# A change to a kernel

A Trainium2 kernel in raw Bass for eight cores. Each change is traced through the code before it is run; then its result is given, and at the end why.

## The inputs

From the reference program:

~~~python
kernel_name = 'mk_sandwich_d1_jaxref_1024_6cb6ac'
def setup_inputs(seed: int = 0):
    np.random.seed(seed)
    _w = jnp.asarray
    def _L0_attn_setup():
        import jax, jax.numpy as jnp
        import numpy as np
        EMB, HEADS, HIDDEN = (1024, 16, 64)
        BS, N = (2, 2048)
        key = jax.random.key(seed)
        ks = jax.random.split(key, 7)
        s_in = 1.0 / np.sqrt(EMB)
        s_u = 1.0 / np.sqrt(HEADS * HIDDEN)
        return {'x': jax.random.normal(ks[0], (BS, N, EMB), dtype=jnp.float32), 'w_q': jax.random.uniform(ks[1], (EMB, HEADS * HIDDEN), jnp.float32, -s_in, s_in), 'w_k': jax.random.uniform(ks[2], (EMB, HEADS * HIDDEN), jnp.float32, -s_in, s_in), 'w_v': jax.random.uniform(ks[3], (EMB, HEADS * HIDDEN), jnp.float32, -s_in, s_in), 'w_u': jax.random.uniform(ks[4], (HEADS * HIDDEN, EMB), jnp.float32, -s_u, s_u), 'b_u': jax.random.uniform(ks[5], (EMB,), jnp.float32, -s_u, s_u)}
    _L0_attn_in = _L0_attn_setup()
    def _L0_ffn_setup():
        import jax, jax.numpy as jnp
        import numpy as np
        from jax import lax
        T, B, I, M, O = (256, 64, 1024, 1024, 1024)
        def _xavier(key, shape):
            fan_out, fan_in = shape
            limit = float(np.sqrt(6.0 / (fan_in + fan_out)))
            return jax.random.uniform(key, shape, jnp.float32, -limit, limit)
        key = jax.random.key(seed)
        ks = jax.random.split(key, 9)
        x = jax.random.normal(ks[0], (T, B, I), jnp.float32)
        return {'x': x, 'wf': _xavier(ks[1], (M, I)), 'uf': _xavier(ks[2], (M, M)), 'bf': jnp.zeros((M,), jnp.float32), 'wi': _xavier(ks[3], (M, I)), 'ui': _xavier(ks[4], (M, M)), 'bi': jnp.zeros((M,), jnp.float32), 'wc': _xavier(ks[5], (M, I)), 'uc': _xavier(ks[6], (M, M)), 'bc': jnp.zeros((M,), jnp.float32), 'wo': _xavier(ks[7], (O, I)), 'uo': _xavier(ks[8], (O, M)), 'bo': jnp.zeros((O,), jnp.float32), 'in_c': jnp.zeros((M,), jnp.float32)}
    _L0_ffn_in = _L0_ffn_setup()
    _d = {
        "L0_attn_x": _L0_attn_in["x"],
        "L0_attn_w_q": _L0_attn_in["w_q"],
        "L0_attn_w_k": _L0_attn_in["w_k"],
        "L0_attn_w_v": _L0_attn_in["w_v"],
        "L0_attn_w_u": _L0_attn_in["w_u"],
        "L0_attn_b_u": _L0_attn_in["b_u"],
        "L0_ffn_wf": _L0_ffn_in["wf"],
        "L0_ffn_uf": _L0_ffn_in["uf"],
        "L0_ffn_bf": _L0_ffn_in["bf"],
        "L0_ffn_wi": _L0_ffn_in["wi"],
        "L0_ffn_ui": _L0_ffn_in["ui"],
        "L0_ffn_bi": _L0_ffn_in["bi"],
        "L0_ffn_wc": _L0_ffn_in["wc"],
        "L0_ffn_uc": _L0_ffn_in["uc"],
        "L0_ffn_bc": _L0_ffn_in["bc"],
        "L0_ffn_wo": _L0_ffn_in["wo"],
        "L0_ffn_uo": _L0_ffn_in["uo"],
        "L0_ffn_bo": _L0_ffn_in["bo"],
        "L0_ffn_in_c": _L0_ffn_in["in_c"],
    }
    _x0 = _d["L0_attn_x"]
    _d["L0_attn_x"] = jax.random.normal(jax.random.fold_in(jax.random.key(seed), 1), (16, 2048, 1024), dtype=_x0.dtype)
    del _x0
    return _d
~~~

## The kernel

This version passes the check below. Parts that the changes do not touch are left out, as marked.

~~~python
import math
import numpy as np
import ml_dtypes
import concourse.bass as bass
import concourse.mybir as mybir
from concourse.bass_utils import run_bass_kernel_spmd
F32 = mybir.dt.float32
BF16 = mybir.dt.bfloat16
I32 = mybir.dt.int32
AF = mybir.ActivationFunctionType
ALU = mybir.AluOpType
NCORES = 8
SEQ = 2048
D = 1024
NB = 16
NT = 16
# ... lines 17 to 20 left out
KVS = 64 * NB
LAG = 2
NZ = 16 * NB
NEX = 3
U0 = KVS - 16
UGAP = 10
UPRE = 3
END = U0 + UGAP * UPRE + 6
NU = 2 * NT
# ... lines 30 to 37 left out
FFN = ("wu", "wf", "wi", "wc", "uf", "ui", "uc", "uo", "wo")
def sub3(a, off, d1, d2):
    return bass.AP(a.tensor, a.offset + off, [[a.ap[0][0], a.ap[0][1]], d1, d2])
def sub4(a, off, d1, d2, d3):
    return bass.AP(a.tensor, a.offset + off, [[a.ap[0][0], a.ap[0][1]], d1, d2, d3])
def build_program():
# ... lines 44 to 55 left out
    bu_d = din("bu", [1, D])
# ... lines 57 to 59 left out
    bo_d = din("bo", [1, D])
# ... lines 61 to 63 left out
    ffnb = {n: dint(n + "_b", [128, 8192], BF16) for n in FFN}
# ... lines 65 to 68 left out
    def at(name, cols, dt, off=None, parts=128):
        size = cols * (2 if dt == BF16 else 4)
        if off is None:
            off = top[0]
            top[0] += (size + 31) // 32 * 32
        return nc.alloc_sbuf_tensor_at(name, [parts, cols], dt, offset=off, align_bytes=32).ap()
# ... lines 75 to 103 left out
    xs = [at(f"xs{i}", 1024, F32) for i in range(4)]
    o_lnb = here()
    lnb = [at(f"lnb{i}", 1024, BF16) for i in range(4)]
    identb = at("identb", 128, BF16)
    ones1 = at("ones1", 128, BF16)
# ... lines 109 to 114 stand in the diff
    sd = [at(f"sd{i}", 16, F32) for i in range(3)]
# ... lines 116 to 133 left out
    W = {"wu": at("wu_sb", 8192, BF16, o_b0),
# ... lines 135 to 155 left out
    bu_row = at("bu_row", 1024, BF16, o_pad)
    bo_row = at("bo_row", 1024, BF16, o_qx)
# ... lines 158 to 161 left out
    with ctx:
        E = ctx.enter_context
        def sem(name):
            return E(nc.semaphore(name))
        PA = E(nc.psum_tensor("PA", [128, 2048], F32)).ap()
        PB = E(nc.psum_tensor("PB", [128, 2048], F32)).ap()
        PT = [PA[:, 0:1024], PA[:, 1024:2048], PB[:, 0:1024], PB[:, 1024:2048]]
        SP2 = [PA[:, 0:512], PA[:, 512:1024]]
        T0 = [PB[:, 512 * i:512 * (i + 1)].bitcast(BF16) for i in range(2)]
        TO = PB[:, 1536:2048].bitcast(BF16)
        TL = [PA[:, 1024:1536].bitcast(BF16), PB[:, 1024:1536].bitcast(BF16)]
        KP = [PA[:, 1024:1536], PA[:, 1536:2048]]
        VP = [PB[:, 1024:1536], PB[:, 1536:2048]]
# ... lines 175 to 177 left out
        def done(u, g, j):
            return 14 * u + 7 * g + j + 1
        ALLP = 14 * 64
        def tform(gamma, f):
            return tf[:, 6144 * (gamma % 3) + 2048 * f:6144 * (gamma % 3) + 2048 * (f + 1)]
# ... lines 183 to 192 left out
        def vdest(u, g, half, par):
            return sub4(va[u % 2], 260 * (8 * g + par) + 130 * half, [520, 4], [65, 2], [1, 64])
        def v4(a):
            return sub4(a, 0, [128, 4], [64, 2], [1, 64])
        def k3(a):
            return sub3(a, 0, [128, 4], [1, 128])
        s_setup = sem("s_setup")
        s_small = sem("s_small")
        s_brow = sem("s_brow")
        s_wst = sem("s_wst")
        s_wc = sem("s_wc")
        s_wcq = [sem(f"s_wcq{u}") for u in range(4)]
        s_ws0 = sem("s_ws0")
        s_ws = sem("s_ws")
        s_wq = sem("s_wq")
        s_cf = {n: sem("s_cf_" + n) for n in FFN}
# ... lines 209 to 219 left out
        s_st = sem("s_st")
        s_rs = sem("s_rs")
        s_ap = sem("s_ap")
        s_q = sem("s_q")
        s_qe = sem("s_qe")
        s_w = [sem(f"s_w{j}") for j in range(7)]
        s_k = sem("s_k")
        s_v = sem("s_v")
# ... lines 228 to 230 left out
        s_kc = {(h, p): sem(f"s_kc{h}{p}") for h in range(2) for p in range(2)}
        s_vs0 = sem("s_vs0")
        s_vs1 = sem("s_vs1")
        s_vt0 = sem("s_vt0")
# ... lines 235 to 240 stand in the diff
        s_msk = sem("s_msk")
# ... lines 242 to 244 left out
        s_wl = {n: sem("s_wl_" + n) for n in FFN}
# ... lines 246 to 259 left out
        s_l2e = sem("s_l2e")
# ... lines 261 to 281 left out
        def _(sp):
            def load_x(z):
                if z >= 3:
                    sp.wait_ge(s_ap if z < 19 else s_st, z - 2)
                b, j = divmod(z, 16)
                sp.dma_start(out=xs[z % 3], in_=xg[b, 128 * j:128 * (j + 1), :]
                             ).then_inc(s_x[z % 3], 16)
# ... lines 289 to 311 left out
            def store_rq(b):
                sp.wait_ge(s_rs, 4 * b + 4)
                if b >= 1:
                    sp.wait_ge(s_rq[(b - 1) % 2], 16 * ((b - 1) // 2 + 1))
                sp.dma_start(out=bass.AP(qrow.tensor, qrow.offset,
                                         [[qrow.ap[0][0], 1], [16, 16], [1, 16]]),
                             in_=r8[b % 3][0:16, :]).then_inc(s_qr, 16)
# ... lines 319 to 326 left out
            def store_w(u):
                if u == 0:
                    sp.wait_ge(s_ws0, 1)
                    sp.wait_ge(s_wcq[0], 16)
                    sp.dma_start(out=wscr[0], in_=wb).then_inc(s_wst, 16)
                else:
                    sp.wait_ge(s_ws, 4 * u)
                    sp.dma_start(out=wscr[u][:, 0:7168], in_=w2).then_inc(s_wst, 16)
            def load_w(u, j):
                sp.wait_ge(s_v, done(u - 1, 1, j))
                sp.wait_ge(s_wst, 16 * min(u + 1, 4))
                sp.dma_start(out=wb[:, 1024 * j:1024 * (j + 1)],
                             in_=wscr[u % 4][:, 1024 * j:1024 * (j + 1)]).then_inc(s_w[j], 16)
# ... lines 340 to 349 left out
            def load_ffn(name):
                sp.wait_ge(s_cf[name], 64)
                for h in range(2):
                    sp.dma_start(out=W[name][:, 4096 * h:4096 * (h + 1)],
                                 in_=ffnb[name][:, 4096 * h:4096 * (h + 1)]
                                 ).then_inc(s_wl[name], 16)
# ... lines 356 to 395 left out
            for z in range(3, 6):
                load_x(z)
            for G in range(END + 16):
                A, i = G - 16, G % 16
                a = A // 16
                u = G // 16 + 1
                if G < 17:
                    load_x(6 + G)
                if G == 10:
                    load_xt(16)
                if 11 <= G < 15:
                    store_mean(5 + G)
                if 12 <= G < 16:
                    load_mean(4 + G)
                if G % 64 == 1 and G < KVS:
                    if G > 1:
                        store_rq(G // 64)
                if G % 64 == 2 and G > 2 and G < KVS:
                    load_rq(G // 64)
                if G == 12:
                    store_rq(0)
                if G == 13:
# ... lines 418 to 424 left out
                if G >= 20 and z < NZ:
                    if G % 4 == 0:
                        store_mean(z)
                    if G % 4 == 1:
                        if z + 3 < NZ:
# ... lines 430 to 436 stand in the diff
                if u < 64:
                    if i == 9:
                        load_w(u, 0)
                    if i >= 11:
                        load_w(u, i - 10)
                if i == 0 and 1 <= u - 1 < 64:
                    load_w(u - 1, 6)
# ... lines 444 to 446 left out
                if G == 64 * 15 + 3:
                    sp.wait_ge(s_v, 14 * 60)
                    sp.wait_ge(s_q, 60)
                    load_ffn("wu")
                    load_ffn("wf")
                if A == U0 - 8:
                    sp.wait_ge(s_ap, NZ)
                    load_ofr(0)
                    load_ofr(1)
                if A == U0 + 1:
# ... lines 457 to 468 stand in the diff
                        u_stores(w - 1)
# ... lines 470 to 505 left out
        def _(gp):
# ... lines 507 to 513 left out
            def chained():
                gp.wait_ge(s_pl, npl[0])
            def cast_w(u):
                dst = wb if u == 0 else w2
                if u > 0:
                    gp.wait_ge(s_wst, 16 * u)
                for d0, d1, c0 in ((0, 2048, 0), (4096, 5120, 2048), (6144, 7168, 3072)):
                    gp.dma_start(out=dst[:, d0:d1], in_=wkv_d[u][:, c0:c0 + d1 - d0]
                                 ).then_inc(s_wc, 16)
                gp.dma_start(out=wb[:, 7168:9216] if u == 0 else wscr[u][:, 7168:9216],
                             in_=wq_d[u]).then_inc(s_wcq[u], 16)
            def weight_forms(u):
                A11, A12, S2, S1, S3, S4, A22 = (w2[:, 1024 * j:1024 * (j + 1)] for j in range(7))
                gp.wait_ge(s_wc, 48 * (u + 1))
                gp.tensor_tensor(S1, S3, A22, ALU.add).then_inc(s_ws, 1)
                gp.wait_ge(s_ws, 4 * u - 3)
                gp.tensor_tensor(S2, S1, A11, ALU.subtract).then_inc(s_ws, 1)
                gp.tensor_tensor(S3, A11, S3, ALU.subtract).then_inc(s_ws, 1)
                gp.wait_ge(s_ws, 4 * u - 2)
                gp.tensor_tensor(S4, A12, S2, ALU.subtract).then_inc(s_ws, 1)
            def pair_forms(b, p):
                e, o = EO[b % 2]
                g = p // 4
                gamma = 2 * b + g
                if b == 0:
                    gp.wait_ge(s_e0, 2 * p + 2)
                elif g == 1:
                    gp.wait_ge(s_v, done(4 * b - 1, 0, 6))
                elif b >= 2:
                    gp.wait_ge(s_v, done(4 * b - 5, 1, 6))
                else:
                    gp.wait_ge(s_wst, 64)
                b11 = sub3(e, 128 * p, [1024, 4], [1, 128])
                b21 = sub3(e, 4096 + 128 * p, [1024, 4], [1, 128])
                b12 = sub3(o, 128 * p, [1024, 4], [1, 128])
                b22 = sub3(o, 4096 + 128 * p, [1024, 4], [1, 128])
                t1, t2, t4 = (sub3(tform(gamma, f), 128 * (p % 4), [512, 4], [1, 128])
                              for f in range(3))
                chained()
                if b > 0:
                    gp.wait_ge(s_ap, 16 * b + 2 * p + 2)
                chain(gp.tensor_copy(sub3(qx[b % 2], 16 * p, [128, 4], [1, 16]),
                                     sub3(o, 128 * p, [1024, 4], [1, 16])))
                chain(gp.tensor_tensor(t1, b12, b11, ALU.subtract))
                chained()
                chain(gp.tensor_tensor(b12, b22, b12, ALU.subtract))
                chained()
                chain(gp.tensor_tensor(t2, b12, b11, ALU.add))
                chained()
                gp.tensor_tensor(t4, b21, t2, ALU.subtract).then_inc(s_tp, 1)
# ... lines 564 to 571 left out
            for i in range(NEX):
# ... lines 573 to 583 stand in the diff
                gp.wait_ge(s_xt[k], 16 * ((z - 16) // 3 + 1))
                gp.wait_ge(s_bc[z % 4], 16 * ((z - 16) // 4 + 1))
                if b >= 2:
                    gp.wait_ge(s_v, done(4 * b - 5, 1, 6))
                    gp.wait_ge(s_q, 4 * (b - 1))
                x3 = sub3(xt[k], 0, [128, 8], [1, 128])
                gp.tensor_tensor(sub3(EO[b % 2][j % 2], 128 * (j // 2), [1024, 8], [1, 128]), x3,
                                 sub3(bc[z % 4], 0, [0, 8], [1, 128]), ALU.subtract
                                 ).then_inc(s_ap, 1)
            def apply_l2(w):
# ... lines 594 to 596 left out
                gp.tensor_scalar(l2b[w % 2], x1t[w % 2], lrs[w % 2][:, 0:1],
                                 lnmr[w % 2][:, 0:1], ALU.mult, ALU.add).then_inc(s_l2a, 1)
            for z in range(10):
                apply_rows(z)
            for G in range(END + 16):
                A, i = G - 16, G % 16
                if G < 6:
                    apply_rows(10 + G)
                if G in (1, 3, 5, 7):
                    pair_forms(0, 4 + G // 2)
                if G == 1:
                    cast_w(1)
                if G == 6:
# ... lines 610 to 627 left out
                if 1 < b <= NB and q == 4:
                    pair_forms(b - 1, 7)
                k = 2 * ((G // 16 - 6) // 3) + (G // 16 - 6) % 3
                if i == 12 and 6 <= G // 16 < 60 and (G // 16 - 6) % 3 != 2 and k < 4 * len(FFN):
                    name, h = FFN[k // 4], k % 4
                    gp.dma_start(out=ffnb[name][:, 2048 * h:2048 * (h + 1)],
# ... lines 634 to 641 stand in the diff
                    if 1 <= w <= UPRE and r == 4:
                        apply_l2(w - 1)
            for t in range(NT):
                for m in range(8):
                    w = UPRE + 2 * t + (m >= 5)
# ... lines 647 to 656 left out
        def _(ve):
# ... lines 658 to 663 left out
            def ln_first(z):
                ve.wait_ge(s_x[z % 3], 16 * (z // 3 + 1))
                chain(ve.bn_stats(bnb[z % 4][:, 0:6], xs[z % 3][:, 0:512]))
            def ln_second(z):
                chain(ve.bn_stats(bnb[z % 4][:, 6:12], xs[z % 3][:, 512:1024]))
            def ln_mean(z):
# ... lines 670 to 675 stand in the diff
                chain(ve.tensor_tensor(S1, S3, A22, ALU.add))
                chained()
                chain(ve.tensor_tensor(S2, S1, A11, ALU.subtract))
                chain(ve.tensor_tensor(S3, A11, S3, ALU.subtract))
                chained()
                ve.tensor_tensor(S4, A12, S2, ALU.subtract).then_inc(s_ws0, 1)
            def pair_forms(p):
                e, o = EO[0]
                ve.wait_ge(s_e0, 2 * p + 2)
                b11 = sub3(e, 128 * p, [1024, 4], [1, 128])
                b21 = sub3(e, 4096 + 128 * p, [1024, 4], [1, 128])
                b12 = sub3(o, 128 * p, [1024, 4], [1, 128])
                b22 = sub3(o, 4096 + 128 * p, [1024, 4], [1, 128])
                t1, t2, t4 = (sub3(tform(0, f), 128 * p, [512, 4], [1, 128]) for f in range(3))
                chain(ve.tensor_copy(sub3(qx[0], 16 * p, [128, 4], [1, 16]),
                                     sub3(o, 128 * p, [1024, 4], [1, 16])))
                chain(ve.tensor_tensor(t1, b12, b11, ALU.subtract))
                chained()
                chain(ve.tensor_tensor(b12, b22, b12, ALU.subtract))
                chained()
                chain(ve.tensor_tensor(t2, b12, b11, ALU.add))
                chained()
                ve.tensor_tensor(t4, b21, t2, ALU.subtract).then_inc(s_tp0, 1)
# ... lines 699 to 705 left out
            def evac_q(u):
                b = u // 4
                ve.wait_ge(s_q, u + 1)
                ve.wait_ge(s_rq[b % 2], 16 * (b // 2 + 1))
                if u == 0:
                    ve.wait_ge(s_setup, SETUP)
# ... lines 712 to 718 stand in the diff
            def full_stats(src, bn, dst):
# ... lines 720 to 802 left out
            def ln_all(z):
                ln_first(z)
                ln_second(z)
                ln_mean(z)
            def mask(A):
# ... lines 808 to 811 left out
                ve.tensor_tensor(diag, diag, sub3(mtab, 48 - zc, [64, 4], [1, 16 + zc]),
# ... lines 813 to 819 stand in the diff
                    ve.tensor_tensor(kdest(u, g, 0, 0), k3(yb), k3(ks), ALU.add
                                     ).then_inc(s_kc[0, 0], 1)
                if j == 4:
                    ve.wait_ge(s_kt0, gamma + 1)
                    ve.wait_ge(s_k, done(u, g, 4))
                    ve.tensor_tensor(kdest(u, g, 1, 1), k3(x), k3(ks), ALU.add
                                     ).then_inc(s_kc[1, 1], 1)
                if j == 5:
                    ve.wait_ge(s_ks1, gamma + 1)
                    ve.wait_ge(s_k, done(u, g, 5))
                    ve.tensor_tensor(kdest(u, g, 0, 1), k3(yb), k3(ks1), ALU.add
# ... lines 831 to 837 stand in the diff
                    ve.tensor_tensor(vdest(u, g, 0, 0), v4(yb), v4(vs), ALU.add
                                     ).then_inc(s_vc[0, 0], 1)
                if j == 4:
                    ve.wait_ge(s_vt0, gamma + 1)
                    ve.wait_ge(s_v, done(u, g, 4))
                    ve.tensor_tensor(vdest(u, g, 1, 1), v4(x), v4(vs), ALU.add
                                     ).then_inc(s_vc[1, 1], 1)
                if j == 5:
                    ve.wait_ge(s_vs1, gamma + 1)
# ... lines 847 to 858 stand in the diff
                if G == 16:
                    ve.wait_ge(s_small, 48)
                if 0 <= a < 64 and i == LAG + 8:
# ... lines 862 to 866 left out
                if G < KVS:
# ... lines 868 to 871 left out
                    for g, j, kv in STEP_PRODUCTS[i]:
                        if kv == "k":
                            read_k(G // 16, g, j)
# ... lines 875 to 882 stand in the diff
                    if r == 0:
# ... lines 884 to 953 left out
        def _(sc):
# ... lines 955 to 974 left out
            def evac_t0(z):
                sc.wait_ge(s_t0, z + 1)
                sc.copy(sub3(EO[0][z % 2], 128 * (z // 2), [1024, 8], [1, 128]),
                        sub3(T0[z % 2], 0, [128, 8], [1, 128])).then_inc(s_e0, 1)
# ... lines 979 to 987 left out
            def evac_l2(w):
# ... lines 989 to 993 left out
                elif t < 2:
                    sc.wait_ge(s_av, U0)
# ... lines 996 to 1002 stand in the diff
                sc.wait_ge(s_act, nact[0])
# ... lines 1004 to 1019 left out
            def shift_x(w):
                p = w % 2
                sc.wait_ge(s_xm[p], 16 * (w // 2 + 1))
                sc.wait_ge(s_urs, w + 1)
# ... lines 1024 to 1030 stand in the diff
                if j == 2:
                    sc.wait_ge(s_k, done(u, g, 2))
                    sc.copy(ks1, x).then_inc(s_ks1, 1)
                if j == 3:
                    sc.wait_ge(s_k, done(u, g, 3))
                    sc.copy(ks, yb).then_inc(s_kt0, 1)
                if j == 6:
# ... lines 1038 to 1044 stand in the diff
                if j == 2:
                    sc.wait_ge(s_v, done(u, g, 2))
                    sc.copy(vs1, x).then_inc(s_vs1, 1)
# ... lines 1048 to 1065 stand in the diff
                if 0 <= A < KVS:
# ... lines 1067 to 1078 left out
                                      scale=r8[A // 64 % 3][:, i:i + 1]).then_inc(s_exp, 1)
# ... lines 1080 to 1098 stand in the diff
                    if w < UPRE and r == 0:
                        evac_of(w)
                    if w < UPRE and r == 7:
                        u_rs(w)
                    if w < UPRE and r == 8:
# ... lines 1104 to 1110 stand in the diff
                for m in range(8):
                    n = 8 * t + m
# ... lines 1113 to 1119 stand in the diff
                    if m == 0 and w < NU:
                        evac_of(w)
                    if m == 4 and w + 1 < NU:
# ... lines 1123 to 1143 left out
        def _(te):
# ... lines 1145 to 1165 left out
            def av(A):
                a, i = divmod(A, 16)
                vs = 16 * i
                te.wait_ge(s_msk, A + 1)
                if i == 0:
                    te.wait_ge(s_sd, 2 * (a // 4) + min(a % 4, 1) + 1)
                if i % 8 < 2:
                    for half in range(2):
                        te.wait_ge(s_vc[half, i % 2], 2 * a + i // 8 + 1)
                for blk in range(i // 8, 2):
                    if i == 0 and a > 0:
                        te.wait_ge(s_nrm, 2 * a - 1 + blk)
                    for hq in range(4):
                        q0 = 256 * hq + 128 * blk
                        mm = te.matmul(PB[:, 512 * blk + 65 * hq:512 * blk + 65 * (hq + 1)],
                                       ex[A % NEX][:, q0:q0 + 128],
                                       va[a % 2][:, 260 * i + 65 * hq:260 * i + 65 * (hq + 1)],
                                       start=(i == 0 and hq == 0), stop=(i == 7 + 8 * blk),
                                       skip_group_check=True)
                mm.then_inc(s_av, 1)
            def operands(u, g, j, kv):
                b, n = divmod(u, 4)
                if g == 0:
                    if u > 0:
                        te.wait_ge(s_w[j], 16 * u)
                    elif j == 0:
                        te.wait_ge(s_wc, 48)
                    elif j == 2:
                        te.wait_ge(s_ws0, 1)
                if n == 0 and kv == "k":
                    if j == 0:
                        te.wait_ge(s_ap if b else s_e0, 16 * b + 8 * g + 8)
                    if j == 2 and b + g == 0:
                        te.wait_ge(s_tp0, 4)
                    elif j == 2:
# ... lines 1201 to 1213 stand in the diff
                    te.wait_ge(s_kc[0, 0], gamma + 1)
                if j == 4:
                    te.wait_ge(s_ks1, gamma + 1)
                if j == 5:
                    te.wait_ge(s_kt0, gamma + 1)
                if j == 6:
                    te.wait_ge(s_kc[1, 1], gamma + 1)
                operands(u, g, j, "k")
                for c in range(4):
                    mm = te.matmul(out, wb[:, 1024 * j + 128 * c:1024 * j + 128 * (c + 1)],
                                   form(u, g, j, c), start=(c == 0 and j in (0, 1, 3)),
                                   stop=True, skip_group_check=True)
# ... lines 1226 to 1236 stand in the diff
                    te.wait_ge(s_vc[0, 0], gamma + 1)
                if j == 4:
                    te.wait_ge(s_vs1, gamma + 1)
                if j == 5:
                    te.wait_ge(s_vt0, gamma + 1)
                if j == 6:
                    te.wait_ge(s_vc[1, 1], gamma + 1)
                operands(u, g, j, "v")
                for pp in range(4):
                    for c in range(4):
                        mm = te.matmul(out[:, 128 * pp:128 * (pp + 1)],
# ... lines 1248 to 1257 left out
            def q_quad(u):
# ... lines 1259 to 1265 left out
                for pl in range(2):
                    for par in range(2):
                        for c in range(8):
                            if par == 0 or c >= 4:
                                x = sub3((e, o)[par], 1024 * c, [128, 8], [1, 16])
# ... lines 1271 to 1277 stand in the diff
                mm.then_inc(s_q, 1)
            def transpose_x(z):
                te.wait_ge(s_ap, z + 1)
                if z == 0:
                    te.wait_ge(s_setup, 2)
                if z >= 2:
                    te.wait_ge(s_e0, z - 1)
                for c in range(8):
                    mm = te.transpose(T0[z % 2][:, 128 * c:128 * (c + 1)],
                                      lnb[z % 4][:, 128 * c:128 * (c + 1)], identb)
                mm.then_inc(s_t0, 1)
            def transpose_of(w):
# ... lines 1290 to 1295 left out
                for c in range(8):
                    mm = te.transpose(TO[:, 128 * c:128 * (c + 1)],
                                      ofr[w % 2][:, 128 * c:128 * (c + 1)], identb)
# ... lines 1299 to 1312 stand in the diff
                t, st = divmod(w, 2)
                if dc0 == 0:
# ... lines 1315 to 1324 stand in the diff
                        te.matmul(PT[3][:, 512 * j:512 * (j + 1)],
                                  oft[t % 2][:, 256 * dc + 128 * st:256 * dc + 128 * (st + 1)],
                                  W["wu"][:, 1024 * dc + 512 * j:1024 * dc + 512 * (j + 1)],
                                  start=(dc == 0), stop=False, skip_group_check=True)
                if dc1 == 8:
                    for j in range(2):
                        mm = te.matmul(PT[3][:, 512 * j:512 * (j + 1)], ones1[0:1, :],
                                       bu_row[0:1, 512 * j:512 * (j + 1)],
                                       start=False, stop=True, skip_group_check=True)
                    mm.then_inc(s_u, 1)
            def gate_x(n):
                t, m = divmod(n, 8)
                P = PT[n % 3]
                if m == 0:
                    te.wait_ge(s_l2e, 2 * (t + 1))
                if n == 0:
                    for name in ("wf", "wi", "wc"):
# ... lines 1342 to 1348 stand in the diff
                    te.wait_ge(s_gact, n - 2)
                for gi, name in ((0, "wf"), (1, "wi"), (2, "wc")):
# ... lines 1351 to 1355 left out
            def gate_u(n):
                t, m = divmod(n, 8)
                P = PT[n % 3]
# ... lines 1359 to 1364 left out
                for gi, name in ((0, "uf"), (1, "ui"), (2, "uc")):
                    for jc in range(8):
                        mm = te.matmul(P[:, 256 * gi:256 * (gi + 1)],
                                       W[name][:, 1024 * jc + 128 * m:1024 * jc + 128 * (m + 1)],
                                       cb[t % 2][:, 256 * jc:256 * (jc + 1)],
                                       start=False, stop=(jc == 7), skip_group_check=True)
# ... lines 1371 to 1377 stand in the diff
                u = G // 16
                todo = STEP_PRODUCTS[i] if G < KVS else ()
                if 0 <= A < KVS:
# ... lines 1381 to 1395 stand in the diff
                if A >= U0:
                    w, r = divmod(A - U0, UGAP)
                    if r == 0 and w < UPRE:
# ... lines 1399 to 1405 stand in the diff
                t, m = divmod(n, 8)
# ... lines 1407 to 1413 stand in the diff
                if m == 0 and w < NU:
                    transpose_of(w)
                if m == 4 and w + 1 < NU:
# ... lines 1417 to 1435 left out
            def add_cuo(f):
                st = f % 2
                te.wait_ge(s_cuoe, 2)
                for h in range(2):
                    mm = te.matmul(PT[f % 4][:, 512 * h:512 * (h + 1)], identb,
                                   cuo[st][:, 512 * h:512 * (h + 1)],
                                   start=False, stop=True, skip_group_check=True)
                mm.then_inc(s_wo, 1)
# ... lines 1444 to 1449 stand in the diff
                for mc in range(8):
# ... lines 1451 to 1455 left out
                for h in range(2):
                    mm = te.matmul(PT[2 + st][:, 512 * h:512 * (h + 1)], ones1[0:1, :],
# ... lines 1458 to 1527 left out
~~~

## The check

Each version is built for the chip and then run in the instruction-level simulator with its race detector on. The run must end, and the outputs must be finite and agree with the reference within bounds. A version can fail by a data race, a semaphore race, a deadlock, NaN or inf, wrong values, a read of memory that it has not written, or a refusal by the build. The simulator fills memory that was never written with NaN and refuses most reads of bytes that still belong to an earlier tile.

## Change 1, to the kernel above

~~~diff
--- before.py
+++ after.py
@@ -109,6 +109,7 @@
     mtab = at("mtab", 256, BF16)
     bnb = [at(f"bnb{i}", 12, F32) for i in range(4)]
     mv = [at(f"mv{i}", 32, F32) for i in range(3)]
+    nm = at("nm", 16, F32)
     lv = [at(f"lv{i}", 4, F32) for i in range(2)]
     r8 = [at(f"r8_{i}", 16, F32) for i in range(3)]
     lnr = [at(f"lnr{i}", 16, F32) for i in range(3)]
@@ -235,6 +236,7 @@
         s_vc = {(h, p): sem(f"s_vc{h}{p}") for h in range(2) for p in range(2)}
         s_pl = sem("s_pl")
         s_tp0 = sem("s_tp0")
+        s_nm = sem("s_nm")
         s_tp = sem("s_tp")
         s_s = sem("s_s")
         s_exp = sem("s_exp")
@@ -430,7 +432,7 @@
                             load_x(z + 3)
                         load_xt(z)
                         load_mean(z)
-                if G == 2:
+                if G == 9:
                     store_w(0)
                 if G in (9, 18, 27):
                     store_w(G // 9)
@@ -457,12 +459,6 @@
                     sp.wait_ge(s_ap, NZ)
                     load_xm(0)
                     load_xm(1)
-                    sp.wait_ge(s_v, ALLP)
-                    load_ffn("wi")
-                    load_ffn("wc")
-                    load_ffn("uf")
-                    load_ffn("ui")
-                    load_ffn("uc")
                 if A >= U0:
                     w, r = divmod(A - U0, UGAP)
                     if r == 5 and 1 <= w <= UPRE:
@@ -573,11 +569,11 @@
                 ms = gp.memset(ex[i], 0.0)
             ms.then_inc(s_setup, 1)
             def apply_rows(z):
-                gp.wait_ge(s_st, z + 1)
+                gp.wait_ge(s_nm, z + 1)
                 if z >= 4:
                     gp.wait_ge(s_t0, z - 3)
-                gp.tensor_scalar(lnb[z % 4], xs[z % 3], mv[0][:, 2 * z:2 * z + 1], 1.0,
-                                 ALU.subtract, ALU.mult).then_inc(s_ap, 1)
+                gp.tensor_scalar(lnb[z % 4], xs[z % 3], 1.0, nm[:, z:z + 1],
+                                 ALU.mult, ALU.add).then_inc(s_ap, 1)
             def apply_ln(z):
                 b, j = divmod(z, 16)
                 k = (z - 16) % 3
@@ -634,8 +630,16 @@
                                  in_=ffn_d[name][:, 2048 * h:2048 * (h + 1)]
                                  ).then_inc(s_cf[name], 16)
                 if A == U0 + 1:
-                    gp.wait_ge(s_q, 64)
+                    gp.wait_ge(s_v, ALLP)
+                    for name in ("wi", "wc", "uf", "ui", "uc"):
+                        gp.wait_ge(s_cf[name], 64)
+                        for h in range(2):
+                            gp.dma_start(out=W[name][:, 4096 * h:4096 * (h + 1)],
+                                         in_=ffnb[name][:, 4096 * h:4096 * (h + 1)]
+                                         ).then_inc(s_wl[name], 16)
+                if A == U0 - 2:
                     gp.dma_start(out=bu_row[0:1, :], in_=bu_d).then_inc(s_brow, 16)
+                if A == U0 + 2:
                     gp.dma_start(out=bo_row[0:1, :], in_=bo_d).then_inc(s_brow, 16)
                 if A >= U0:
                     w, r = divmod(A - U0, UGAP)
@@ -670,6 +674,10 @@
                 b, j = divmod(z, 16)
                 chained()
                 ve.bn_aggr(mv[b % 3][:, 2 * j:2 * j + 2], bnb[z % 4]).then_inc(s_st, 1)
+                if z < 16:
+                    ve.wait_ge(s_st, z + 1)
+                    ve.tensor_scalar(nm[:, z:z + 1], mv[0][:, 2 * z:2 * z + 1], -1.0, None,
+                                     ALU.mult).then_inc(s_nm, 1)
             def weight_forms():
                 A11, A12, S2, S1, S3, S4, A22 = (wb[:, 1024 * j:1024 * (j + 1)] for j in range(7))
                 ve.wait_ge(s_wc, 48)
@@ -712,7 +720,7 @@
                 for h in range(2):
                     r = slice(64 * h, 64 * (h + 1))
                     mm = ve.tensor_tensor(sub4(qb[u % 2][r, :], 512 * h, [256, 2], [16, 16], [1, 16]),
-                                          sub4(KP[u % 2][r, :], 0, [256, 2], [16, 16], [1, 16]),
+                                          sub4(KP[0][r, :], 0, [256, 2], [16, 16], [1, 16]),
                                           sub4(rq[b % 2][r, :], 0, [0, 2], [1, 16], [16, 16]),
                                           ALU.mult)
                 mm.then_inc(s_qe, 1)
@@ -813,7 +821,7 @@
                                  ALU.min).then_inc(s_msk, 1)
             def read_k(u, g, j):
                 gamma = 2 * u + g
-                x, yb = KP[(u + g) % 2], KP[(u + g + 1) % 2]
+                x, yb = KP[g], KP[1 - g]
                 if j == 1:
                     ve.wait_ge(s_ks0, gamma + 1)
                     ve.wait_ge(s_k, done(u, g, 1))
@@ -831,7 +839,7 @@
                                      ).then_inc(s_kc[0, 1], 1)
             def read_v(u, g, j):
                 gamma = 2 * u + g
-                x, yb = VP[(u + g) % 2], VP[(u + g + 1) % 2]
+                x, yb = VP[g], VP[1 - g]
                 if j == 1:
                     ve.wait_ge(s_vs0, gamma + 1)
                     ve.wait_ge(s_v, done(u, g, 1))
@@ -847,12 +855,15 @@
                     ve.wait_ge(s_v, done(u, g, 5))
                     ve.tensor_tensor(vdest(u, g, 0, 1), v4(yb), v4(vs1), ALU.add
                                      ).then_inc(s_vc[0, 1], 1)
-            for z in range(12):
+                if j == 6:
+                    ve.wait_ge(s_v, done(u, g, 6))
+                    ve.tensor_copy(vdest(u, g, 1, 0), v4(x)).then_inc(s_vc[1, 0], 1)
+            for z in range(10):
                 ln_all(z)
-                if z == 6:
+                if z == 4:
                     weight_forms()
-                if z >= 5 and z % 2 == 1:
-                    pair_forms((z - 5) // 2)
+                if z >= 3 and z % 2 == 1:
+                    pair_forms((z - 3) // 2)
             for G in range(END + 16):
                 A, i = G - 16, G % 16
                 a = A // 16
@@ -875,8 +886,8 @@
                         else:
                             read_v(G // 16, g, j)
                 z, r = 16 + G // 4, G % 4
-                if G < 4:
-                    ln_all(12 + G)
+                if G < 6:
+                    ln_all(10 + G)
                 elif 10 <= G < 14:
                     ln_all(6 + G)
                 elif 20 <= z < NZ:
@@ -996,7 +1007,7 @@
                 else:
                     sc.wait_ge(s_s, n_scores(KVS - 1, 1))
                 sc.copy(sub3(l2[t % NL2], 128 * st, [256, 8], [1, 128]),
-                        sub3(TL[w >= UPRE], 0, [128, 8], [1, 128])).then_inc(s_l2e, 1)
+                        sub3(TL[w >= UPRE - 1], 0, [128, 8], [1, 128])).then_inc(s_l2e, 1)
             def small_chain(inst):
                 nact[0] += 1
                 inst.then_inc(s_act, 1)
@@ -1024,7 +1035,7 @@
                 sc.activation(xmt[p], xmt[p], AF.Identity,
                               bias=unm[p][:, 0:1]).then_inc(s_xsh, 1)
             def snap_k(u, g, j):
-                x, yb = KP[(u + g) % 2], KP[(u + g + 1) % 2]
+                x, yb = KP[g], KP[1 - g]
                 if j == 0:
                     sc.wait_ge(s_k, done(u, g, 0))
                     sc.copy(ks, x).then_inc(s_ks0, 1)
@@ -1038,7 +1049,7 @@
                     sc.wait_ge(s_k, done(u, g, 6))
                     sc.copy(kdest(u, g, 1, 0), k3(x)).then_inc(s_kc[1, 0], 1)
             def snap_v(u, g, j):
-                x, yb = VP[(u + g) % 2], VP[(u + g + 1) % 2]
+                x, yb = VP[g], VP[1 - g]
                 if j == 0:
                     sc.wait_ge(s_v, done(u, g, 0))
                     sc.copy(vs, x).then_inc(s_vs0, 1)
@@ -1048,18 +1059,14 @@
                 if j == 3:
                     sc.wait_ge(s_v, done(u, g, 3))
                     sc.copy(vs, yb).then_inc(s_vt0, 1)
-                if j == 6:
-                    sc.wait_ge(s_v, done(u, g, 6))
-                    sc.copy(vdest(u, g, 1, 0), v4(x)).then_inc(s_vc[1, 0], 1)
             def snap(u, g, j, kv):
                 if kv == "k":
                     snap_k(u, g, j)
                 else:
                     snap_v(u, g, j)
             sc.wait_ge(s_setup, 1)
-            for z in range(12):
-                if z >= 2:
-                    evac_t0(z - 2)
+            for z in range(8):
+                evac_t0(z)
             for G in range(END + 16):
                 A, i = G - 16, G % 16
                 a = A // 16
@@ -1080,19 +1087,19 @@
                 if G < KVS:
                     g, j, kv = STEP_PRODUCTS[i][0]
                     snap(G // 16, g, j, kv)
+                    if G < 8:
+                        evac_t0(8 + G)
                 if 0 <= A < KVS and i < 8:
                     exp_pair(A, 1)
                 if G < KVS and COUNTS[i] == 2:
                     g, j, kv = STEP_PRODUCTS[i][1]
                     snap(G // 16, g, j, kv)
-                if G < 6:
-                    evac_t0(10 + G)
                 if 8 <= G < 12:
                     group_stats(G - 8)
                 if G == 15:
                     group_stats(4)
-                k = (G + 49) // 16
-                if G >= 31 and i == 15 and k < NZ // 4:
+                k = (G + 38) // 16
+                if G >= 26 and i == 10 and k < NZ // 4:
                     group_stats(k)
                 if A >= U0:
                     w, r = divmod(A - U0, UGAP)
@@ -1104,7 +1111,7 @@
                         shift_x(w)
                     if 1 <= w <= UPRE and r == 3:
                         l2_rs(w - 1)
-                    if 1 <= w <= UPRE and r == 5:
+                    if 1 <= w < UPRE and r == 5:
                         evac_l2(w - 1)
             sc.wait_ge(s_small, 48)
             for t in range(NT):
@@ -1113,7 +1120,7 @@
                     w = UPRE + 2 * t + (m >= 5)
                     f, i, g = gates[n % 2]
                     P = PT[n % 3]
-                    if m == 0 and t > 0 and w - 1 < NU:
+                    if m == 0 and w - 1 < NU:
                         evac_l2(w - 1)
                     if m == 4 and w < NU:
                         evac_l2(w)
@@ -1201,13 +1208,13 @@
                         te.wait_ge(s_tp, 8 * b + 4 * g)
             def k_prod(u, g, j):
                 gamma = 2 * u + g
-                out = KP[(u + g + (j in (1, 3, 5))) % 2]
-                if j == 0 and gamma > 0:
-                    te.wait_ge(s_kc[0, 1] if g else s_kc[1, 0], gamma)
-                if j == 1 and g == 1:
+                out = KP[(g + (j in (1, 3, 5))) % 2]
+                if j == 0 and g == 1:
+                    te.wait_ge(s_kc[0, 1], gamma)
+                if j == 0 and g == 0 and u > 0:
+                    te.wait_ge(s_qe, u)
+                if j == 1 and gamma > 0:
                     te.wait_ge(s_kc[1, 0], gamma)
-                if j == 1 and g == 0 and u > 0:
-                    te.wait_ge(s_qe, u)
                 if j == 2:
                     te.wait_ge(s_ks0, gamma + 1)
                 if j == 3:
@@ -1226,11 +1233,11 @@
                 mm.then_inc(s_k, 1)
             def v_prod(u, g, j):
                 gamma = 2 * u + g
-                out = VP[(u + g + (j in (1, 3, 5))) % 2]
+                out = VP[(g + (j in (1, 3, 5))) % 2]
                 if j == 0 and gamma > 0:
-                    te.wait_ge(s_vc[0, 1] if g else s_vc[1, 0], gamma)
+                    te.wait_ge(s_vc[0, 1], gamma)
                 if j == 1 and gamma > 0:
-                    te.wait_ge(s_vc[1, 0] if g else s_vc[0, 1], gamma)
+                    te.wait_ge(s_vc[1, 0], gamma)
                 if j == 2:
                     te.wait_ge(s_vs0, gamma + 1)
                 if j == 3:
@@ -1271,7 +1278,7 @@
                             else:
                                 x = qx[b % 2][:, 128 * c:128 * (c + 1)]
                             col = 7168 + 256 * c + 128 * pl
-                            mm = te.matmul(sub3(KP[u % 2], 256 * pl + 16 * par, [32, 8], [1, 16]),
+                            mm = te.matmul(sub3(KP[0], 256 * pl + 16 * par, [32, 8], [1, 16]),
                                            wb[:, col:col + 128], x,
                                            start=(pl == 0 and par == 0 and c == 0),
                                            stop=True, skip_group_check=True)
@@ -1299,14 +1306,14 @@
                 mm.then_inc(s_tof, 1)
             def transpose_l2(w):
                 te.wait_ge(s_l2a, w + 1)
-                if w < UPRE:
+                if w < UPRE - 1:
                     for c in s_kc.values():
                         te.wait_ge(c, 128)
                     te.wait_ge(s_qe, 64)
                     if w > 0:
                         te.wait_ge(s_l2e, w)
                 for c in range(8):
-                    mm = te.transpose(TL[w >= UPRE][:, 128 * c:128 * (c + 1)],
+                    mm = te.transpose(TL[w >= UPRE - 1][:, 128 * c:128 * (c + 1)],
                                       l2b[w % 2][:, 128 * c:128 * (c + 1)], identb)
                 mm.then_inc(s_t2, 1)
             def u_part(w, dc0, dc1):
@@ -1315,10 +1322,10 @@
                     te.wait_ge(s_oe, w + 1)
                     if w == 0:
                         te.wait_ge(s_wl["wu"], 32)
-                        te.wait_ge(s_brow, 32)
+                        te.wait_ge(s_brow, 16)
                     else:
                         te.wait_ge(s_x1, w)
-                    if w > UPRE:
+                    if w >= UPRE:
                         te.wait_ge(s_l2e, w)
                 for dc in range(dc0, dc1):
                     for j in range(2):
@@ -1342,7 +1349,7 @@
                         te.wait_ge(s_wl[name], 32)
                     te.wait_ge(s_exp, n_scores(KVS - 1, 1))
                 if n == 1:
-                    te.wait_ge(s_l2e, UPRE)
+                    te.wait_ge(s_l2e, UPRE - 1)
                 if n == 2:
                     te.wait_ge(s_nrm, 128)
                 if n >= 3:
@@ -1371,7 +1378,7 @@
                     if gi == 1:
                         mm.then_inc(s_gfi, 1)
                 mm.then_inc(s_gg, 1)
-            for z in range(10):
+            for z in range(8):
                 transpose_x(z)
             for G in range(END + 16):
                 A, i = G - 16, G % 16
@@ -1381,15 +1388,17 @@
                     scores(A, 0)
                     if i >= 8:
                         scores(A, 1)
+                if LAG <= A < KVS + LAG and i == 15:
+                    av(A - LAG)
                 if G < KVS and i == 15:
                     q_quad(u)
                 for g, j, kv in todo[0:1]:
                     product(u, g, j, kv)
-                if G < 6:
-                    transpose_x(10 + G)
+                if G < 8:
+                    transpose_x(8 + G)
                 if 0 <= A < KVS and i < 8:
                     scores(A, 1)
-                if LAG <= A < KVS + LAG:
+                if LAG <= A < KVS + LAG and i != 15:
                     av(A - LAG)
                 for g, j, kv in todo[1:2]:
                     product(u, g, j, kv)
@@ -1399,7 +1408,7 @@
                         transpose_of(w)
                     if 1 <= r < 5 and w < UPRE:
                         u_part(w, 2 * r - 2, 2 * r)
-                    if r == 5 and 1 <= w <= UPRE:
+                    if r == 5 and 1 <= w < UPRE:
                         transpose_l2(w - 1)
             gate_x(0)
             for n in range(NF):
@@ -1407,7 +1416,7 @@
                 w = UPRE + 2 * t + (m >= 5)
                 if n + 1 < NF:
                     gate_x(n + 1)
-                if m == 0 and t > 0 and w - 1 < NU:
+                if m == 0 and w - 1 < NU:
                     transpose_l2(w - 1)
                 if m == 4 and w < NU:
                     transpose_l2(w)
@@ -1444,6 +1453,7 @@
             wo_tile(0)
             wo_tile(1)
             te.wait_ge(s_wl["uo"], 32)
+            te.wait_ge(s_brow, 32)
             te.wait_ge(s_cb, 8 * NT)
             te.wait_ge(s_x1, NU)
             for st in range(2):
~~~

### Trace

1. Hunks in order.
- New SBUF tile `nm` [128,16] F32 (64 bytes a partition), and new semaphore `s_nm`.
- SP: `store_w(0)` moves from G==2 to G==9; five `load_ffn` calls and `sp.wait_ge(s_v, ALLP)` leave SP.
- GP: `apply_rows` waits `s_nm` and adds `nm`; five FFN weight loads arrive at A==U0+1; the `bu_row` and `bo_row` loads move to U0-2 and U0+2.
- VE: `ln_mean` writes `nm` for z<16; Q evacuation reads KP[0]; KP and VP are indexed by g; `read_v` gains j==6; the prologue covers 10 tiles instead of 12.
- SC: TL split moves to UPRE-1; snaps are indexed by g; V j==6 is removed; `evac_t0` and `group_stats` are rescheduled.
- TE: product waits are exchanged, `q_quad` uses KP[0], TL split, `s_brow` waits are 16 then 32, transposes are rescheduled, `av` at i==15 moves forward.

2. `nm`. Writer: `ve.tensor_scalar(nm[:, z:z + 1], mv[0][:, 2 * z:2 * z + 1], -1.0, None, ALU.mult).then_inc(s_nm, 1)`, after `ve.wait_ge(s_st, z + 1)`. Reader: GP after `gp.wait_ge(s_nm, z + 1)`. For z=0 the count is 1, for z=15 it is 16. The column is written before it is read, and all operands are in SBUF. x·1 + (−mean) is the former x − mean. Closed.

3. K banks. For g=0, j=0,2,4,6 write KP[0] and j=1,3,5 write KP[1]; for g=1 the two swap. At u=5,g=1 (gamma 11), j=0 writes KP[1], last read by j=5 of gamma 10: `s_kc[0, 1]` >= 11 covers it. Then j=1 writes KP[0], last read by j=6: `s_kc[1, 0]` >= 11. At u=6,g=0 (gamma 12), j=0 writes KP[0], last read by `evac_q(5)`: `s_qe` >= 6. Then j=1 writes KP[1], and `s_kc[1, 0]` >= 12 covers its j=6 read. The banks are covered. The place of `evac_q` in VE's step is left out, so whether the earlier `s_qe` wait stalls is not decided by these lines.

4. V banks. j=0 writes the bank that the previous gamma used as `yb`, whose last read raises `s_vc[0, 1]`; j=1 writes the bank read at j=6, which raises `s_vc[1, 0]`. Both waits ask for gamma. The j=6 read is now on VE and removed from SC, so there is one increment per gamma still. Closed.

5. Start-up transposes. TE and SC do z=0..7 first, then 8+G for G<8. The first K product waits `s_e0` >= 8, which z=0..7 supply. `pair_forms(0, 4)` on GP at G=1 waits `s_e0` >= 10; z=8 and 9 are transposed at TE G=0 and 1, from rows GP applied in its prologue. VE `pair_forms(3)` after z=9 waits `s_e0` >= 8. No stall in these.

6. `store_w(0)` at G==9. Question: who waits for this store? `cast_w(u)` on GP has `if u > 0: gp.wait_ge(s_wst, 16 * u)`, and GP calls `if G == 1: cast_w(1)`, a line the diff leaves alone. So GP at its G=1 needs `s_wst` >= 16. In the printed lines `s_wst` is raised only in `store_w`, and the first call is `store_w(0)`; `store_w(1)` waits `s_ws` >= 4, which comes from `weight_forms(1)` after `cast_w(1)` itself.

7. What must SP pass before its G=9 store? The loop body starts with `if G < 17: load_x(6 + G)`, ahead of the store. `load_x(z)` has `sp.wait_ge(s_ap if z < 19 else s_st, z - 2)`. Values: G=0, z=6 needs `s_ap` >= 4; G=2, z=8 needs 6; G=8, z=14 needs 12; G=9, z=15 needs 13.

8. What has GP supplied at the `cast_w(1)` wait? `s_ap` is raised once by each `apply_rows` and each `apply_ln`, both on GP. The prologue `for z in range(10)` gives 10. G=0 runs `apply_rows(10)`: 11. G=1 runs `apply_rows(11)`: 12, then `pair_forms(0, 4)`, then `cast_w(1)`. The thirteenth increment is `apply_rows(12)` at G=2, later in GP's own program. `apply_ln` handles z>=16 and comes after that.

9. Could either engine get past its wait? GP stands at `s_wst` >= 16 with `s_ap` = 12. SP passes G=8 (12 is enough) and stands at G=9 in `load_x(15)`, which needs 13, with `store_w(0)` the unreached statement below it. Each engine runs its own instruction stream with its own program counter, as the Trainium skill's architecture page states, so neither reaches the statement that releases the other. In the earlier version the store stood at G==2, behind `load_x(8)` only, whose threshold is 6, within GP's prologue count of 10. The left-out lines in GP's loop begin after the G==1 cast, and those in SP's loop begin after the G==13 test, so neither precedes these waits. The cycle is closed by printed lines and does not depend on timing.

10. Remaining places. `bu_row` at A==U0-2 gives `s_brow` 16 for `u_part(0)`, and 32 is awaited before the `bo_row` use; whether U0-2 is late enough for `o_pad`'s former contents rests on left-out lines. The five FFN loads on GP sit behind `s_v` >= ALLP. TL: with UPRE=3, w=2 now uses TL[1] and `evac_l2(2)` runs at t=0, m=0, matched by `transpose_l2(2)`; `u_part(3)` waits `s_l2e` >= 3. None of these is reached before the stall.

11. Weighing: the bank renumbering and `nm` hold. The moved store forms a cycle SP (`s_ap` >= 13) → GP (`s_wst` >= 16) → SP on every schedule, early in the run. The forecast is a deadlock, with GP in `cast_w(1)` and SP in `load_x(15)`.

Verdict before the run: it deadlocks (chance of passing: 3 in 100).

### Result

The version deadlocked.

~~~text
DeadlockException: Deadlock detected!
simulate(): machine quiescent with 5 timeline(s) still parked — deadlock:
  Core 0: PL waits for SP, SP waits for PL.
  Core 0: PL is stuck at I-5007 (EventSemaphore, just before kernel.py:517): s_wst (Sem103) is 0 and must be >= 16. SP I-229 (DMACopy, kernel.py:333) would add 16, but comes 4 instructions after I-225, where SP is stuck; 3 more instructions would add to it.
  Core 0: SP is stuck at I-225 (EventSemaphore, just before kernel.py:289): s_ap (Sem143) is 12 and must be >= 13. PL I-5014 (TensorScalarPtr, kernel.py:575) would add 1, but comes 7 instructions after I-5007, where PL is stuck; 243 more instructions would add to it.
  Core 0: ACT is stuck at I-17907 (EventSemaphore, just before kernel.py:988): s_t0 (Sem137) is 12 and must be >= 13. PE I-25670 (Matmult, kernel.py:1293) would add 1, but comes 9 instructions after I-25661, where PE is stuck; 3 more instructions would add to it.
  Core 0: DVE is stuck at I-7944 (EventSemaphore, just before kernel.py:833): s_k (Sem153) is 4 and must be >= 5. PE I-25675 (Matmult, kernel.py:1230) would add 1, but comes 14 instructions after I-25661, where PE is stuck; 891 more instructions would add to it.
  Core 0: PE is stuck at I-25661 (EventSemaphore, just before kernel.py:1293): s_ap (Sem143) is 12 and must be >= 13. PL I-5014 (TensorScalarPtr, kernel.py:575) would add 1, but comes 7 instructions after I-5007, where PL is stuck; 243 more instructions would add to it.
~~~

## Trying a fix

Steps 6 to 9 already found this fault: PL waits for `s_wst` 16 in `cast_w(1)` with `s_ap` at 12, while SP waits for 13 in `load_x(15)`, four instructions ahead of the store. The last safe step is G == 8, where `load_x(14)` needs 12. Two printed slips also go: group 4 counted twice in `s_rs`, `s_brow` unordered.

~~~diff
--- before.py
+++ after.py
@@ -433,5 +433,5 @@
                         load_xt(z)
                         load_mean(z)
-                if G == 9:
+                if G == 8:
                     store_w(0)
                 if G in (9, 18, 27):
@@ -641,4 +641,5 @@
                     gp.dma_start(out=bu_row[0:1, :], in_=bu_d).then_inc(s_brow, 16)
                 if A == U0 + 2:
+                    gp.wait_ge(s_brow, 16)
                     gp.dma_start(out=bo_row[0:1, :], in_=bo_d).then_inc(s_brow, 16)
                 if A >= U0:
@@ -1099,6 +1100,6 @@
                 if G == 15:
                     group_stats(4)
-                k = (G + 38) // 16
-                if G >= 26 and i == 10 and k < NZ // 4:
+                k = (G + 49) // 16
+                if G >= 31 and i == 15 and k < NZ // 4:
                     group_stats(k)
                 if A >= U0:
~~~

At G == 8 SP needs only the 12 increments that PL has given, so the store releases the cast. (26 + 38) // 16 is 4, a repeat of G == 15, so `store_rq(1)` would likely see 8 before group 7; the earlier schedule counts each group once. The added wait orders the second `s_brow` increment after the first. The left-out places of `evac_q` and `o_pad` remain the risk, so a pass is likelier than not. Chance of passing: 66 in 100.

The patched version passed the check.

The run confirms that the patched version passes; it was not run on a chip. The store at G == 8 cures the cycle, with no slack: `load_x(14)` needs exactly the 12 counts. The change's new `group_stats` schedule is given up, and the `bo_row` load no longer overlaps the `bu_row` load. Neither of those hunks was tested alone. The calls printed show `group_stats(4)` made twice; that each raises `s_rs` was a guess at left-out lines.

## Why change 1 failed

The rule is in the code: two in-order instruction streams each wait for a count that the other issues later. Before the change the last `load_x` ahead of the store was `load_x(8)` at G==2, whose threshold of 6 the 10 increments of GP's prologue meet. A chip would hang too (not run), since engines meet only through semaphores.

No run showed a second fault. For `s_brow` the rule is that an increment which a wait did not count is safe only when ordered after the wait or after the increments counted; the added `gp.wait_ge(s_brow, 16)` gives the latter.

The trace in hindsight. The forecast was right, and by the real cause: step 6 found the `s_wst` dependence, and steps 7 to 9 closed the cycle with the values in the message. Step 5's "No stall in these" holds for the `s_e0` waits it names; the ACT and PE stalls in the message, at z=12 of its transposes, follow from the GP stall.

Step 3 left the place of `evac_q` open and step 10 left `o_pad`'s former contents open, both on lines left out. The failing run stopped before either; the patched version ran through both and passed, though the lines themselves stay unseen.

Step 9 said that no left-out line precedes the two waits. That is false: lines of a loop body run on every pass, so GP's left-out lines run at G=0 and SP's at G=0 to 8, before the waits. The cycle stands all the same, since the message shows both counts short.

Step 10 also took `s_brow` 16 as enough for `u_part(0)`, but in the failing version no printed line made the `bo_row` load, which raises the same semaphore, wait for the `bu_row` load, so the count alone did not show that `bu_row` had landed. The patched version adds that wait.

The trace also listed `group_stats` as rescheduled without working out its argument: at G=26, (26 + 38) // 16 is 4, the group already called at G == 15, and group 7 moves from G=63 to G=74, after `store_rq(1)` at G=65. No run tested that schedule past the deadlock.

To carry over. When a store or load is moved later on one queue, find every wait on its semaphore and compare the other engine's issued count there with each threshold the moving queue must now pass first.
